# A change to a kernel

A Trainium2 kernel in raw Bass. Each change is traced through the code before it is run; then its result is given, and at the end why.

## The inputs

The reference program's inputs, by name, type and shape:

~~~text
x: float32 [8, 100, 512]
ctx_2048: float32 [8, 361, 512]
L0_attn_proj_in_w: float32 [512, 512]
L0_attn_proj_in_b: float32 [512]
L0_attn_proj_out_w: float32 [512, 512]
L0_attn_proj_out_b: float32 [512]
L0_attn_A: float32 [512, 16]
L0_attn_B_w: float32 [16, 512]
L0_attn_C_w: float32 [512, 16]
L0_attn_D_param: float32 [512]
L0_xattn_ln_w: float32 [512]
L0_xattn_ln_b: float32 [512]
L0_xattn_wq: float32 [2048, 512]
L0_xattn_wq_scale: float32 []
L0_xattn_q_in_scale: float32 [512]
L0_xattn_wqx: float32 [2048, 512]
L0_xattn_wqx_scale: float32 []
L0_xattn_qx_in_scale: float32 [512]
L0_xattn_wk: float32 [1024, 512]
L0_xattn_wk_scale: float32 []
L0_xattn_k_in_scale: float32 [512]
L0_xattn_wv: float32 [1024, 512]
L0_xattn_wv_scale: float32 []
L0_xattn_v_in_scale: float32 [512]
L0_xattn_w_kv_x: float32 [2048, 512]
L0_xattn_qln_w: float32 [128]
L0_xattn_qln_b: float32 [128]
L0_xattn_kln_w: float32 [128]
L0_xattn_kln_b: float32 [128]
L0_xattn_qxln_w: float32 [128]
L0_xattn_qxln_b: float32 [128]
L0_xattn_kxln_w: float32 [128]
L0_xattn_kxln_b: float32 [128]
L0_xattn_wproj: float32 [512, 4096]
L0_xattn_proj_w_scale: float32 []
L0_xattn_proj_in_scale: float32 []
L0_xattn_proj_smooth: float32 [4096]
L0_ffn_w1: float32 [2048, 512]
L0_ffn_b1: float32 [2048]
L0_ffn_w2: float32 [512, 2048]
L0_ffn_b2: float32 [512]
L1_attn_wq: float32 [512, 3072]
L1_attn_wkv_a: float32 [512, 192]
L1_attn_wkv_b: float32 [128, 4096]
L1_attn_wo: float32 [2048, 512]
L1_xattn_q_w: float32 [512, 512]
L1_xattn_q_b: float32 [512]
L1_xattn_k_w: float32 [512, 512]
L1_xattn_k_b: float32 [512]
L1_xattn_v_w: float32 [512, 512]
L1_xattn_v_b: float32 [512]
L1_xattn_k_img_w: float32 [512, 512]
L1_xattn_k_img_b: float32 [512]
L1_xattn_v_img_w: float32 [512, 512]
L1_xattn_v_img_b: float32 [512]
L1_xattn_o_w: float32 [512, 512]
L1_xattn_o_b: float32 [512]
L1_xattn_norm_q_w: float32 [512]
L1_xattn_norm_k_w: float32 [512]
L1_xattn_norm_k_img_w: float32 [512]
L1_ffn_w_gate_up: float32 [4096, 512]
L1_ffn_w_proj: float32 [512, 2048]
~~~

## The kernel

This version passes the check below. Parts that the changes do not touch are left out, as marked.

~~~python
import numpy as np
import concourse.bass as bass
from concourse import mybir
from contextlib import ExitStack
F32 = mybir.dt.float32
BF16 = mybir.dt.bfloat16
F32R = mybir.dt.float32r
I16 = mybir.dt.int16
ACT = mybir.ActivationFunctionType
ALU = mybir.AluOpType
AX_X = mybir.AxisListType.X
P = 128
B, T, D = 8, 100, 512
N = B * T
C = D // P
HALF = N // 2
TC = 361
S = 16
# ... lines 19 to 27 left out
PARAM_AT, _at = {}, 0
for _name, _w in PARAM_WIDTHS.items():
    PARAM_AT[_name] = _at
    _at += _w
NPARAM = _at
class Core:
# ... lines 34 to 38 left out
    def release(self):
        self.nc.clear_and_free_semaphores(self.held)
        self.nc.all_engine_barrier()
        self.held = []
def layer_norm(nc, core, tag, src, dst, eps, affine=None, fetch=None):
    QUARTER = N // 4
    with ExitStack() as ctx:
# ... lines 46 to 48 left out
        spare = ctx.enter_context(nc.sbuf_tensor(f"{tag}_spare", [P, 1], F32))
        mean_ready, cen_ready, sq_ready, var_ready, std_ready, inv_ready, scaled = (core.sem(f"{tag}_{n}") for n in (
            "mean_ready", "cen_ready", "sq_ready", "var_ready", "std_ready", "inv_ready", "scaled"))
        block = ctx.enter_context(nc.Block())
# ... lines 53 to 98 left out
class HalfNorm:
    def __init__(self, core, tag, src, dst, eps, mean_bank, var_banks, sem=None, row_sums=()):
        self.row_sums = row_sums
        self.core, self.src, self.dst, self.eps = core, src, dst, eps
# ... lines 103 to 166 left out
    def invert(self, dve, u, i):
        tok = self.tok(u, i)
        dve.wait_ge(self.std_ready, 2 * u + i + 1)
        dve.reciprocal(self.std[:, tok], self.std[:, tok]).then_inc(self.inv_ready, 1)
# ... lines 171 to 179 left out
def mixer_stage(nc, core, a, fetch):
    X = core.X
    with ExitStack() as ctx:
        def sb(name, shape, dt=F32):
            return ctx.enter_context(nc.sbuf_tensor(f"mix_{name}", shape, dt))
# ... lines 185 to 200 left out
        block = ctx.enter_context(nc.Block())
# ... lines 202 to 296 left out
        def _(act):
            act.dma_start(decay[:, :], a["mix_A"]).then_inc(sem["decay_in"], 16)
            act.dma_start(core.params[:, :], a["params"]).then_inc(sem["params_in"], 16)
# ... lines 300 to 392 left out
G = 8
TF_PIECE = 2 * C * F // (G * B)
# ... lines 395 to 398 left out
PARTS = 5
# ... lines 400 to 403 left out
CTX_SLOTS = 2
# ... lines 405 to 409 left out
def norm_quantise_stage(nc, core, a, tokens, w_raw, weights, w_vi, w_vt, early_in, ring_in, values, block):
    X, psum = core.X, core.psum
# ... lines 412 to 416 left out
    with ExitStack() as ctx:
        def sb(name, shape, dt=F32):
            return ctx.enter_context(nc.sbuf_tensor(f"nq_{name}", shape, dt))
# ... lines 420 to 424 left out
        edge = sb("edge", [P, C, B])
        w_sum, w_mean = sb("w_sum", [P, C, 6]), sb("w_mean", [P, C, 6])
        y, m = sb("y", [P, 2, C, HALF], BF16), sb("m", [P, 2, C, HALF], BF16)
        gain, shift, spare = sb("gain", [P, 4, C]), sb("shift", [P, 4, C]), sb("spare", [P, 1])
        stage = sb("stage", [P, STAGES, D])
# ... lines 430 to 437 stand in the diff
        def quarter_of(q):
            return slice(q * QUARTER, (q + 1) * QUARTER)
        def spread(t):
# ... lines 441 to 444 left out
        def _(sp):
            sp.dma_start(third[:, :, :], a["context"][2]).then_inc(ring_in[2], 16)
            for u, (b, i) in enumerate(V_UNITS):
                sp.wait_ge(S_["v_out"], u + 1)
                first = int(i == 2)
                sp.dma_start(values[b, i, first:rows_of(u)], stage[first:rows_of(u), u % STAGES, :]).then_inc(v_saved[u % STAGES], 16)
                if i == 2 and b + 3 != B:
                    sp.wait_ge(S_["edge"], b + 1)
                    if b + 3 < B:
                        sp.dma_start(slots[b % 3], a["context"][b + 3]).then_inc(ring_in[b % 3], 16)
                    else:
                        sp.dma_start(slots[b % 3], a["context"][b % 3]).then_inc(early_in["first_contexts"][b % 3], 16)
            u = len(V_UNITS)
            sp.wait_ge(S_["v_out"], u + 1)
            sp.dma_start(values[:, 2, 0, :], last_stage).then_inc(early_in["last_rows_saved"], 16)
# ... lines 460 to 462 left out
        def _(pe):
# ... lines 464 to 466 left out
            def value_unit(u):
# ... lines 468 to 471 left out
                if u >= RING:
                    pe.wait_ge(S_["v_out"], u - RING + 1)
# ... lines 474 to 478 left out
                mm.then_inc(S_["v_mm"], 1)
# ... lines 480 to 486 left out
            pe.wait_ge(S_["v_out"], u - RING + 1)
            pe.wait_ge(S_["edge"], B)
            for k in range(C):
                mm = pe.matmul(psum[0:B, 4 + u % RING, :], edge[:, k, :], w_vi[:, k, :],
                               start=(k == 0), stop=(k == C - 1))
            mm.then_inc(S_["v_mm"], 1)
        @block.scalar
# ... lines 494 to 500 stand in the diff
                                              scale=core.param("v_in", k))
                    last.then_inc(S_["w_scaled"], 1)
                    act.wait_ge(S_["w_scaled"], j + 1)
                    act.activation(weights.v3[:, 0, 0], w_raw[:, :, V_COL:V_COL + P], ACT.Copy).then_inc(S_["w_hi"], 1)
                    return
                own = slice(PART_COL[j], PART_COL[j] + P)
                for k in range(C):
                    last = act.activation(w_raw[:, k, own], w_raw[:, k, own], ACT.Identity, scale=core.param(PART_IN[j], k),
                                          bias=w_mean[:, k, PART_COL[j] // P:PART_COL[j] // P + 1])
                last.then_inc(S_["w_scaled"], 1)
                act.wait_ge(S_["w_scaled"], j + 1)
                act.activation(weights.two[:, 0, j], w_raw[:, :, own], ACT.Copy).then_inc(S_["w_hi"], 1)
# ... lines 513 to 519 stand in the diff
                for c in range(C):
                    last = act.activation(work[:, c, half_of(j % 2)], cen[:, c, half_of(h)], ACT.Identity,
                                          scale=gain[:, n, c:c + 1], bias=shift[:, n, c:c + 1])
                last.then_inc(S_["scaled"], 1)
            def values_out(u):
                act.wait_ge(S_["v_mm"], u + 1)
                if u == len(V_UNITS):
                    act.wait_ge(S_["quantised"], len(units))
                elif u >= STAGES:
                    act.wait_ge(v_saved[u % STAGES], 16 * (u // STAGES))
                act.activation(last_stage if u == len(V_UNITS) else stage[0:rows_of(u), u % STAGES, :], psum[0:rows_of(u), 4 + u % RING, :],
                               ACT.Copy).then_inc(S_["v_out"], 1)
# ... lines 532 to 550 left out
                    scale_weights(scale_weights_after[u])
                if u in scale_inputs_after:
                    scale_inputs(scale_inputs_after[u])
        @block.vector
# ... lines 555 to 562 stand in the diff
                    last = dve.scalar_tensor_tensor(w_mean[:, :, h], w_sum[:, :, h], -1.0 / P, core.params[:, at:at + C],
                                                    ALU.mult, ALU.mult)
                last.then_inc(S_["w_mean"], 1)
            def split_weights(j):
                dve.wait_ge(S_["w_hi"], j + 1)
                if j == PARTS:
                    wv = w_raw[:, :, V_COL:V_COL + P]
                    dve.tensor_tensor(wv, wv, weights.v3[:, 0, 0], ALU.subtract).then_inc(S_["v_rest"], 1)
                    dve.wait_ge(S_["v_rest"], 1)
                    dve.tensor_copy(weights.v3[:, 0, 1], wv).then_inc(S_["v_mid"], 1)
                    return
                dve.tensor_tensor(weights.two[:, 1, j], w_raw[:, :, PART_COL[j]:PART_COL[j] + P], weights.two[:, 0, j],
                                  ALU.subtract).then_inc(S_["w_lo"], 1)
            def norm_twice(h):
                dve.wait_ge(S_["all_ready"], h + 1)
                dve.reciprocal(all_inv[:, half_of(h)], all_std[:, half_of(h)]).then_inc(S_["inv_ready"], 1)
# ... lines 579 to 582 left out
            def quantise(j):
# ... lines 584 to 586 left out
                dve.wait_ge(S_["scaled"], j + 1)
                dve.tensor_scalar(y[:, r], t, FP8_MAX, -FP8_MAX, ALU.min, ALU.max).then_inc(S_["clip_done"], 1)
                dve.wait_ge(S_["clip_done"], j + 1)
                dve.tensor_scalar(m[:, r].bitcast(I16), y[:, r].bitcast(I16), EXPONENT_BITS, None,
                                  ALU.bitwise_and).then_inc(S_["exponent"], 1)
                dve.wait_ge(S_["exponent"], j + 1)
                dve.tensor_scalar(m[:, r], m[:, r], FP8_MIN_NORMAL, ROUND, ALU.max, ALU.mult).then_inc(S_["magic"], 1)
                dve.wait_ge(S_["magic"], j + 1)
                dve.tensor_tensor(t, y[:, r], m[:, r], ALU.add).then_inc(S_["summed"], 1)
                dve.wait_ge(S_["summed"], j + 1)
                dve.tensor_tensor(tokens(n)[:, :, half_of(h)], t, m[:, r], ALU.subtract).then_inc(S_["quantised"], 1)
            def residual(h):
                dve.wait_ge(S_["one_ready"], h + 1)
                dve.reciprocal(one_std[:, half_of(h)], one_std[:, half_of(h)]).then_inc(S_["one_inv"], 1)
                dve.wait_ge(S_["one_inv"], h + 1)
                dve.tensor_tensor(one_std[:, half_of(h)], one_std[:, half_of(h)], all_std[:, half_of(h)],
                                  ALU.mult).then_inc(S_["ratio"], 1)
                dve.wait_ge(S_["ratio"], h + 1)
# ... lines 605 to 608 left out
                    done, 1)
                dve.wait_ge(done, 2 * h + 1)
                dve.tensor_tensor(work[:, 0, half_of(h)], work[:, 0, half_of(h)], work[:, 1, half_of(h)], ALU.add).then_inc(
                    done, 1)
# ... lines 613 to 623 stand in the diff
                mean = psum[:, q // 2, (q % 2) * QUARTER:(q % 2 + 1) * QUARTER]
                dve.tensor_tensor(cen[:, :, quarter_of(q)], X[:, :, quarter_of(q)], spread(mean), ALU.subtract).then_inc(
                    S_["cen_ready"], 1)
            for h in range(2):
# ... lines 628 to 639 left out
        def _(pool):
            for b in range(B):
                pool.wait_ge(ring_in[b % 3], 16 * (b // 3 + 1))
                pool.tensor_copy(edge[:, :, b], slots[b % 3][:, :, TILES[2][0]]).then_inc(S_["edge"], 1)
            pool.wait_ge(S_["v_mid"], 1)
            pool.tensor_tensor(weights.v3[:, 0, 2], w_raw[:, :, V_COL:V_COL + P], weights.v3[:, 0, 1], ALU.subtract).then_inc(
                S_["v_low"], 1)
    return {"v_saved": v_saved, **{n: S_[n] for n in ("v_out", "quantised", "w_lo", "v_low")}}
def grouped_attention(nc, core, a, xqf, xqv, w_raw, weights, kv_raw, o_raw, yf, abs_sums, tern, last_rows_saved,
                      first_contexts, std_rows, quant, block):
    X, psum, ctxT, nrm, two, v3 = core.X, core.psum, core.ctx, tern.nrm, weights.two, weights.v3
    R2 = TILES[2][1]
    with ExitStack() as ctx:
        def sb(name, shape, dt=F32):
            return ctx.enter_context(nc.sbuf_tensor(f"qa_{name}", shape, dt))
# ... lines 655 to 665 left out
        w_sum, w_mean = sb("w_sum", [P, C]), sb("w_mean", [P, C])
# ... lines 667 to 679 left out
        S_ = {n: core.sem(f"qa_{n}") for n in (
            "measured",
            "w_in", "kv_in", "o_in", "sm_in", "scales",
            "w_sum", "w_mean", "w_scaled", "w_hi", "w_lo", "v_scaled", "v_hi", "v_rest", "v_mid", "v_low",
            "o_hi", "o_lo", "rsm_ready", "row_scale_in",
            "unit_mm", "raw_ready", "sq_ready", "hi_ready", "lo_ready", "var_mm", "rows_std", "inv_ready", "inv_saved", "inv_in",
            "scaled", "heads_ready", "v_mm", "v_out",
            "ctx_mm", "ctx_st", "stats_ready", "sd_ready", "recip_done",
            "rs_ready", "ctx_nrm", "tx_mm", "tx_out",
            "s_mm", "nm_ready", "exp_done", "rsum_ready", "prob_ready", "pt_mm",
            "pt_out_act", "pt_out_dve", "o_mm", "o_read", "y_clip", "y_exp", "y_magic", "y_sum",
            "catq_ready", "proj_mm", "proj_out")}
        def steps(step):
            for g in range(G):
# ... lines 694 to 698 left out
        UNITS = 2 * G * PARTS
# ... lines 700 to 717 left out
        def ends_half(n):
            return n % 4 == 3 and n + 1 < G * B
        def part_made(n, since):
            g, j = (n - since) // B, (n - since) % B
            return (g + 1, j) if n >= since and j <= PARTS and g + 1 < G else None
        @block.sync
        def _(sp):
# ... lines 725 to 728 left out
            def load(g, slot):
                if g == 0:
                    sp.dma_start(w_raw[:, :, :], a["qa_w"][1]).then_inc(S_["w_in"], 16)
                if not early(g, 1):
                    sp.wait_ge(S_["o_lo"], g * 4)
                sp.dma_start(o_raw[:, :, :], a["qa_o"][g]).then_inc(S_["o_in"], 16)
                if g + 1 < G:
                    sp.wait_ge(S_["ctx_mm"], max(1, g * B))
                    sp.dma_start(kv_raw[:, 1 - slot], a["qa_kv"][g + 1]).then_inc(S_["kv_in"], 16)
                    load_smooth(g + 1)
            def inverse_rows(m):
                sp.wait_ge(S_["inv_ready"], m + 1)
                sp.dma_start(std_rows[m], rows[:, (m % 4) * T:(m % 4 + 1) * T]).then_inc(S_["inv_saved"], 16)
                sp.wait_ge(S_["inv_saved"], 16 * m + 16)
                if m:
                    sp.wait_ge(S_["scaled"], m)
                sp.dma_start(inv[:, :, :], std_rows[m].unsqueeze(0).broadcast_to([P, PARTS, T])).then_inc(S_["inv_in"], 16)
            def step(g, s, b, n):
                if b == 0:
                    load(g, s)
                if n + 1 < G * B:
                    inverse_rows(n + 1)
                if n + 2 < G * B:
                    sp.wait_ge(S_["ctx_mm"], n + 1)
                    sp.dma_start(ctxT[:, n % 2], a["context"][(n + 2) % B]).then_inc(ctx_in[n % 2], 16)
                if b == 7 and g + 2 < G:
                    sp.wait_ge(S_["w_lo"], (g + 1) * PARTS)
                    sp.wait_ge(S_["v_low"], g + 1)
                    sp.dma_start(w_raw[:, :, :], a["qa_w"][g + 2]).then_inc(S_["w_in"], 16)
            sp.wait_ge(quant["v_low"], 1)
            sp.dma_start(row_scale[:, :], a["qa_wsc"]).then_inc(S_["row_scale_in"], 16)
            sp.dma_start(kv_raw[:, 0], a["qa_kv"][0]).then_inc(S_["kv_in"], 16)
            load_smooth(0)
            sp.wait_ge(last_rows_saved, 16)
            inverse_rows(0)
            steps(step)
            sp.wait_ge(S_["kv_in"], 16 * G)
            sp.wait_ge(S_["w_lo"], (G - 1) * PARTS)
            sp.wait_ge(S_["v_low"], G - 1)
            for j in range(tern.LEAD):
                tern.fetch(sp, a, j, tern.first[:, j, :])
        @block.tensor
        def _(pe):
            ident = core.ident
            def project_unit(u, chunks=range(C)):
                h, j = half_and_part(u)
                bank = bank_of(u)
                if chunks[0] == 0:
                    if h >= 2:
                        pe.wait_ge(S_["w_lo"], (h // 2 - 1) * PARTS + j + 1)
# ... lines 779 to 785 left out
                if chunks[-1] == C - 1:
                    mm.then_inc(S_["unit_mm"], 1)
# ... lines 788 to 798 left out
            def project_values(g, s, b, n):
                if b == 0 and g:
                    pe.wait_ge(S_["v_low"], g)
                if n:
                    pe.wait_ge(S_["v_out"], n)
# ... lines 804 to 807 left out
                mm.then_inc(S_["v_mm"], 1)
            def project_context(g, s, b, n):
# ... lines 810 to 813 left out
                if n < CTX_SLOTS:
                    pe.wait_ge(first_contexts[n], 16)
                else:
                    pe.wait_ge(ctx_in[n % 2], 16 * (n // 2))
                for i, (t0, rows) in enumerate(TILES):
                    if i == 2:
                        pe.wait_ge(S_["v_out"], n + 1)
# ... lines 821 to 824 left out
                mm.then_inc(S_["ctx_mm"], 1)
# ... lines 826 to 850 left out
            def weigh_values(b, n):
# ... lines 852 to 857 left out
                mm.then_inc(S_["o_mm"], 1)
            def project_out(g, quad, c, u, bank=4):
                if quad == 0:
                    pe.wait_ge(S_["o_lo"], g * 4 + c + 1)
                if c == 0:
                    pe.wait_ge(S_["catq_ready"], u + 4)
                if not early(u, 1) and bank == 4:
                    pe.wait_ge(S_["proj_out"], u)
# ... lines 866 to 869 left out
                mm.then_inc(S_["proj_mm"], 1)
# ... lines 871 to 922 left out
        def _(act):
# ... lines 924 to 936 left out
            def heads_out(n):
# ... lines 938 to 1037 left out
        def _(dve):
            def unit_out(u):
                h, j = half_and_part(u)
                dve.wait_ge(S_["unit_mm"], u + 1)
                if h >= 2:
                    dve.wait_ge(S_["scaled"], 4 * (h - 1))
# ... lines 1044 to 1053 left out
            def invert_rows(m):
                dve.wait_ge(S_["rows_std"], m // 4 + 1)
                own = rows[:, (m % 4) * T:(m % 4 + 1) * T]
                dve.reciprocal(own, own).then_inc(S_["inv_ready"], 1)
            def mean_of_weights(n):
# ... lines 1059 to 1066 left out
                dve.reduce_sum(w_sum[:, :], w_raw[:, :, own], AX_X).then_inc(S_["w_sum"], 1)
                dve.wait_ge(S_["w_sum"], u + 1)
                dve.scalar_tensor_tensor(w_mean[:, :], w_sum[:, :], -1.0 / P, core.params[:, at:at + C], ALU.mult,
                                         ALU.mult).then_inc(S_["w_mean"], 1)
            def low_weights(n):
# ... lines 1072 to 1075 left out
                if j == PARTS:
                    wv = w_raw[:, :, V_COL:V_COL + P]
                    dve.wait_ge(S_["v_hi"], g)
                    dve.tensor_tensor(wv, wv, v3[:, g % 2, 0], ALU.subtract).then_inc(S_["v_rest"], 1)
                    dve.wait_ge(S_["v_rest"], g)
                    dve.tensor_copy(v3[:, g % 2, 1], wv).then_inc(S_["v_mid"], 1)
                    return
                dve.wait_ge(S_["w_hi"], (g - 1) * PARTS + j + 1)
                dve.tensor_tensor(two[:, 1, j], w_raw[:, :, PART_COL[j]:PART_COL[j] + P], two[:, 0, j],
                                  ALU.subtract).then_inc(S_["w_lo"], 1)
            def split_o(g, c):
                if c == 0:
                    dve.wait_ge(S_["o_in"], g * 16 + 16)
                if not early(g, 1):
                    dve.wait_ge(S_["proj_mm"], (g - 1) * B + 5 + c)
                dve.tensor_copy(o2[:, 0, :, c * P:(c + 1) * P], o_raw[:, :, c * P:(c + 1) * P]).then_inc(S_["o_hi"], 1)
            def smooth_root(g, slot):
                dve.wait_ge(S_["sm_in"], g * 16 + 16)
                dve.reciprocal(rsm[:, slot, :], smooth[:, :]).then_inc(S_["rsm_ready"], 1)
            def values_out(b, n):
                dve.wait_ge(S_["v_mm"], n + 1)
                dve.tensor_scalar(v[:, b % 2, :], psum[0:T, 1, 256:256 + P], core.param("wv_scale")[0:T], None,
                                  ALU.mult).then_inc(S_["v_out"], 1)
            def context_stats(n):
                dve.wait_ge(S_["ctx_mm"], n + 1)
# ... lines 1101 to 1107 left out
            def normalise_keys(n):
                dve.wait_ge(S_["sd_ready"], n + 1)
                dve.reciprocal(sd[:, :], sd[:, :]).then_inc(S_["recip_done"], 1)
# ... lines 1111 to 1113 left out
            def maxima(n):
                dve.wait_ge(S_["s_mm"], n + 1)
                dve.reduce_max(nm[:, 0:2], psum[0:T, 6:8, 0:TC], AX_X, negate=True)
                dve.reduce_max(nm[:, 2:4], psum[0:T, 6:8, TC:TC + T], AX_X, negate=True).then_inc(S_["nm_ready"], 1)
            def normalise_probs(n):
                dve.wait_ge(S_["exp_done"], n + 1)
                dve.reciprocal(rsum[:, :], sums[:, :]).then_inc(S_["rsum_ready"], 1)
# ... lines 1121 to 1131 left out
            def read_out(g, s, b, n):
                if b == 0:
                    dve.wait_ge(S_["rsm_ready"], g + 1)
                dve.wait_ge(S_["o_mm"], n + 1)
                dve.tensor_tensor(yf[:, :, :], psum[:, 6, 0:4 * T].rearrange("p (j t) -> p j t", t=T),
                                  rsm[:, s, :].unsqueeze(2).broadcast_to([P, 4, T]), ALU.mult).then_inc(S_["o_read"], 1)
            def quantise(n):
                if not early(n, 1):
                    dve.wait_ge(S_["catq_ready"], n)
                dve.wait_ge(S_["o_read"], n + 1)
                dve.tensor_scalar(yb[:, :, :], yf[:, :, :], FP8_MAX, -FP8_MAX, ALU.min, ALU.max).then_inc(S_["y_clip"], 1)
# ... lines 1143 to 1148 left out
            def add_out(quad, c, u, bank=4):
                dve.wait_ge(S_["proj_mm"], u + 1)
                xs = X[:, c, quad * HALF:(quad + 1) * HALF]
                dve.scalar_tensor_tensor(xs, psum[:, bank, 0:HALF], out_scale[:, :], xs, ALU.mult, ALU.add).then_inc(
                    S_["proj_out"], 1)
            def step(g, s, b, n):
# ... lines 1155 to 1164 left out
                if n + 1 < G * B:
# ... lines 1166 to 1184 left out
                if b == B - 1 and g + 1 < G:
                    smooth_root(g + 1, 1 - s)
            dve.wait_ge(quant["v_out"], len(V_UNITS))
            for saved in quant["v_saved"]:
                dve.wait_ge(saved, 16 * (len(V_UNITS) // len(quant["v_saved"])))
# ... lines 1190 to 1203 left out
            dve.wait_ge(last_rows_saved, 16)
# ... lines 1205 to 1207 left out
            def thresholds():
                scale, half = core.scale, core.half
                dve.wait_ge(tern.all_sum, 1)
                dve.tensor_scalar(scale[:, :], psum[:, 4, 0:2], 1.0 / (D * F), 1e-8, ALU.mult, ALU.max).then_inc(
                    tern.scale_ready, 1)
                dve.wait_ge(tern.scale_ready, 1)
                for i in range(2):
                    for sign in range(2):
                        dve.tensor_scalar(half[:, 2 * i + sign:2 * i + sign + 1], scale[:, i:i + 1], 0.5 - sign, None,
                                          ALU.mult).then_inc(tern.half_ready, 1)
            steps(step)
            last = G * B - 1
# ... lines 1220 to 1224 left out
            dve.wait_ge(S_["measured"], G * B)
            dve.reduce_sum(core.total[:, :], abs_sums[:, :].rearrange("p (w n) -> p w n", w=2), AX_X).then_inc(tern.totalled, 2)
            probs_out(last)
            read_out(G - 1, 1, B - 1, last)
# ... lines 1229 to 1238 left out
        def _(pool):
            def scale_heads(n):
# ... lines 1241 to 1245 left out
                pool.tensor_tensor(heads[:, :, :], raw[:, h % 2, :, (n % 4) * T:(n % 4 + 1) * T], inv[:, :, :],
                                   ALU.mult).then_inc(S_["scaled"], 1)
# ... lines 1248 to 1255 left out
            def low_values(n):
                made = part_made(n, 2)
                if made and made[1] == PARTS:
                    g = made[0]
                    pool.wait_ge(S_["v_mid"], g)
                    pool.tensor_tensor(v3[:, g % 2, 2], w_raw[:, :, V_COL:V_COL + P], v3[:, g % 2, 1],
                                       ALU.subtract).then_inc(S_["v_low"], 1)
            def low_o(g, c):
                cols = slice(c * P, (c + 1) * P)
                pool.wait_ge(S_["o_hi"], g * 4 + c + 1)
                pool.tensor_tensor(o2[:, 1, :, cols], o_raw[:, :, cols], o2[:, 0, :, cols],
                                   ALU.subtract).then_inc(S_["o_lo"], 1)
            def round_off(b, n):
                pool.wait_ge(S_["y_magic"], n + 1)
                pool.tensor_tensor(yt[:, :, :], yb[:, :, :], ym[:, :, :], ALU.add).then_inc(S_["y_sum"], 1)
                if not early(n, B):
                    pool.wait_ge(S_["proj_mm"], n - b % 4 - 4)
                pool.wait_ge(S_["y_sum"], n + 1)
                pool.tensor_tensor(catq[b // 4][:, :, (b % 4) * T:(b % 4 + 1) * T], yt[:, :, :], ym[:, :, :],
                                   ALU.subtract).then_inc(S_["catq_ready"], 1)
# ... lines 1276 to 1282 left out
                for u in behind(n):
                    low_squares(u)
                if b >= C:
                    low_o(g, b - C)
# ... lines 1287 to 1292 stand in the diff
    c = (b + 2) % 4
    if b < 2:
        return g - 1, 0, c, n - OUT_LAG
    if b < OUT_LAG:
        return g - 1, 1, c, n - OUT_LAG
# ... lines 1298 to 1304 stand in the diff
        def sb(name, shape, dt=F32):
            return ctx.enter_context(nc.sbuf_tensor(f"tf_{name}", shape, dt))
        ring = sb("ring", [P, tern.SLOTS - tern.LEAD, 2 * D])
        w_up, w_down = sb("w_up", [P, C, F], F32R), sb("w_down", [P, FC, D], F32R)
        low_up, low_down = sb("low_up", [P, C, P], BF16), sb("low_down", [P, D], BF16)
        hid = sb("hid", [P, 2, HALF])
        h2 = sb("h2", [P, 2, 2, HALF], F32R)
        spare = sb("spare", [P, 1])
        parts = sb("parts", [P, 2, C, N], F32R)
# ... lines 1314 to 1320 stand in the diff
            return whole, whole[:, 0:D].rearrange("p (c o) -> p c o", c=C), whole[:, D:2 * D]
        def half_of(h):
            return slice(h * HALF, (h + 1) * HALF)
        def quarter(i):
            return slice(i * QUARTER, (i + 1) * QUARTER)
        def cols(j):
            return slice(j * P, (j + 1) * P)
        def last_mean_at(i):
# ... lines 1329 to 1334 stand in the diff
                    sp.wait_ge(S_["down_ready"], j - tern.SLOTS + 1)
                tern.fetch(sp, a, j, piece(j)[0])
            early.fetch(sp, a)
        @block.tensor
        def _(pe):
# ... lines 1340 to 1360 left out
            def keep_busy(count):
                for i in range(count):
                    pe.matmul(psum[:, 5, 0:HALF], core.ones[:, :], nrm.sq[:, 0, 0:HALF], start=True, stop=True)
            def mean_of_last(i):
# ... lines 1365 to 1370 stand in the diff
                hidden(at, 1)
                for j in range(FC):
                    last = down(at, j)
                    if j + 2 < FC:
# ... lines 1375 to 1382 left out
            pe.wait_ge(nrm.std_ready, 6)
# ... lines 1384 to 1391 left out
        def _(act):
            def high_parts(at, i):
                tok = nrm.tok(at, i)
                act.wait_ge(nrm.normed, 2 * at + i + 1)
                if i == 0:
                    act.activation(parts[:, 0, :, tok], X[:, :, tok], ACT.Copy)
# ... lines 1398 to 1403 stand in the diff
                for j in range(FC):
                    m, r = at * FC + j, j % 2
                    act.wait_ge(S_["h_mm"], m + 1)
                    act.activation(hid[:, r, :], psum[:, 4 + r, 0:HALF], ACT.Gelu,
# ... lines 1408 to 1427 left out
        def _(dve):
            def ternary_up(j):
                _, up, _ = piece(j)
                dve.wait_ge(tern.raw_in[j % tern.SLOTS], 16 * (j // tern.SLOTS + 1))
# ... lines 1432 to 1454 left out
            dve.wait_ge(tern.half_ready, 4)
# ... lines 1456 to 1498 left out
def gated_ffn_stage(nc, core, a, w, nrm, scratch, text_out, block):
    X, psum = core.X, core.psum
    with ExitStack() as ctx:
        def sb(name, shape, dt=F32):
            return ctx.enter_context(nc.sbuf_tensor(f"gf_{name}", shape, dt))
# ... lines 1504 to 1508 left out
        scaled = sb("scaled", [P, C, HALF])
        spare = sb("spare", [P, 1])
        S_ = {n: core.sem(f"gf_{n}") for n in (
            "zeroed", "part_hi", "part_lo", "h_mm", "gate_ready", "hid_ready", "hi_ready", "h2_ready", "y_all", "y_out",
            "sq_ready", "ssq_ready", "ssq_mm", "rms_ready", "inv_ready", "scaled_ready", "last_mean", "saved")}
# ... lines 1514 to 1521 left out
        def weights(j):
# ... lines 1523 to 1526 left out
        def _(sp):
            sp.wait_ge(text_out["proj_mm"], 2 * C)
# ... lines 1529 to 1534 left out
        def _(pe):
            def hidden(half, j):
# ... lines 1537 to 1539 left out
                for u in range(2):
# ... lines 1541 to 1547 left out
                    for part, k in by_part if first else by_row:
                        if first:
                            pe.wait_ge(S_["part_lo" if part else "part_hi"], half * C + k + 1)
                        mm = pe.matmul(hidden_bank(m, u), weights(j)[:, u, k * P:(k + 1) * P],
# ... lines 1552 to 1571 left out
            for half in range(2):
# ... lines 1573 to 1590 left out
                if half:
                    pe.wait_ge(nrm.std_ready, 6)
# ... lines 1593 to 1637 left out
        def _(dve):
# ... lines 1639 to 1642 left out
            def scale_by_rms(rows):
                for c in rows:
                    dve.tensor_tensor(scaled[:, c, :], psum[:, c, 0:HALF], rms[:, 0, :], ALU.mult).then_inc(
# ... lines 1646 to 1651 left out
            def scale_last_by_rms(i):
                tok = nrm.tok(3, i)
                dve.wait_ge(S_["rms_ready"], 2 + i + 1)
                dve.reciprocal(rms[:, 1, quarter(i)], rms[:, 1, quarter(i)]).then_inc(S_["inv_ready"], 1)
# ... lines 1656 to 1660 left out
                dve.tensor_tensor(X[:, :, tok], X[:, :, tok], scaled[:, :, quarter(i)], ALU.add).then_inc(S_["y_out"], 1)
# ... lines 1662 to 1737 left out
class LatentEarly:
    def __init__(self, nc, ctx):
        self.both = ctx.enter_context(nc.sbuf_tensor("la_w_both", [P, 2 * C * 2 * P], F32))
# ... lines 1741 to 1743 left out
        self.w_qt = ctx.enter_context(nc.sbuf_tensor("la_w_qt", [P, 4, D], F32))
        self.w_kt = ctx.enter_context(nc.sbuf_tensor("la_w_kt", [P, 4, LORA], F32))
# ... lines 1746 to 1751 left out
class TernaryEarly:
    LEAD, SLOTS = 3, 8
    def __init__(self, nc, core, w_raw):
        self.core = core
        self.first = w_raw[:, :, :].rearrange("p c o -> p (c o)").rearrange("p (s x) -> p s x", s=self.LEAD)
        self.nrm = HalfNorm(core, "tf_ln", core.X, core.X, 1e-5, (5, 7, 6, None), ((7, 7), (6, 6), (7, 7), (5, 6)),
                            nc.alloc_semaphore, [("mean", 2), ("var", 2)])
        (self.totalled, self.all_sum, self.scale_ready, self.half_ready) = self.sems = tuple(
            nc.alloc_semaphore(f"tf_{n}") for n in ("totalled", "all_sum", "scale_ready", "half_ready"))
# ... lines 1761 to 1776 left out
def latent_attention_stage(nc, core, a, Y, nrm, early, last, scratch, stored, block):
# ... lines 1778 to 1785 left out
    X, psum = core.X, core.psum
# ... lines 1787 to 1799 left out
    with ExitStack() as ctx:
        def sb(name, shape, dt=F32):
            return ctx.enter_context(nc.sbuf_tensor(f"la_{name}", shape, dt))
# ... lines 1803 to 1820 left out
        S_ = {n: core.sem(f"la_{n}") for n in (
            "tables_in", "values_in", "join_mm", "join_out", "lat_t", "lat_s_out", "lat_mm", "lat_out", "krot_parts", "krot_ready",
            "unit_mm", "act", "dve", "turned", "qrot_ready", "s_mm", "masked", "nm_ready", "exp_done", "rsum_ready",
            "prob_ready", "pt_mm", "pt_out", "o_mm", "o_out", "proj_mm", "proj_out", "copied",
            "gw_ready", "mag_ready", "sign_ready", "sum_mm", "scale_ready", "big_ready", "big_scale", "what_ready",
            "diff_ready", "made_ready")}
        S_.update(wa_in=early.wa_in, wrot_in=early.wrot_in, keys_in=early.keys_in)
# ... lines 1828 to 2220 left out
def image_text_projections(nc, core, a, Y, qn, kT, v, rms, values, early, last, scratch, stored, w_q, ctxT, made, latent,
                           block):
    X, psum = core.X, core.psum
    EPS = 1e-5
    groups = GROUPS
    with ExitStack() as ctx:
        def sb(name, shape, dt=F32):
            return ctx.enter_context(nc.sbuf_tensor(f"itp_{name}", shape, dt))
# ... lines 2229 to 2232 left out
        S_ = {n: core.sem(f"itp_{n}") for n in (
            "ln_summed", "mean_ready", "cen_ready", "ln_sq_ready", "sq_added", "var_ready", "std_ready", "ln_inv_ready", "ln_normed", "q_scaled",
            "w_q", "w_kt", "sq_ready", "inv_ready", "last_diff", "last_made")}
# ... lines 2236 to 2437 left out
def image_text_attention(nc, core, a, qn, kT, v, last_rms, oT, early, nrm, w_q, ring, made, block):
    X, psum = core.X, core.psum
# ... lines 2440 to 2443 left out
    with ExitStack() as ctx:
        def sb(name, shape, dt=F32):
            return ctx.enter_context(nc.sbuf_tensor(f"it_{name}", shape, dt))
        spare = sb("spare", [P, 1])
        vb = sb("vb", [P, C])
        nm, ratio = sb("nm", [T, 2, 4]), sb("ratio", [T, 2, 2])
# ... lines 2450 to 2456 left out
        o_raw = early.both[:, 0:C * T].rearrange("p (c t) -> p c t", c=C)
        S_ = {n: core.sem(f"it_{n}") for n in (
            "wo_in", "vb_ready", "s_mm", "nm_ready", "exp_done", "inv_ready", "ratio_ready", "text_ready", "turned",
            "pt_mm", "pt_out", "o_mm",
            "last_inv", "last_keys", "o_act", "rs_ready", "wide_ready", "r_out", "scaled", "o_out", "proj_mm", "proj_out")}
# ... lines 2462 to 2470 left out
        def _(pe):
# ... lines 2472 to 2487 left out
            def weigh(b, p):
# ... lines 2489 to 2498 left out
                if p == PAIRS - 1:
                    mm.then_inc(S_["o_mm"], 1)
# ... lines 2501 to 2525 left out
            def project(i):
                c, h = i % C, i // C
                if 2 <= i < C:
                    pe.wait_ge(S_["proj_out"], i - 1)
# ... lines 2530 to 2532 left out
                mm.then_inc(S_["proj_mm"], 1)
# ... lines 2534 to 2542 left out
            pe.wait_ge(S_["proj_out"], C)
# ... lines 2544 to 2549 left out
        def _(act):
            def result_out(b):
                act.wait_ge(S_["o_mm"], b + 1)
                if b:
                    act.wait_ge(S_["scaled"], b)
                act.activation(o_raw, psum[:, 6, 0:4 * T].rearrange("p (c t) -> p c t", t=T), ACT.Copy).then_inc(S_["o_act"], 1)
# ... lines 2556 to 2577 left out
        def _(dve):
# ... lines 2579 to 2583 left out
            def maxima(n):
# ... lines 2585 to 2590 left out
                dve.reduce_max(nm[:, r, 0:2], psum[0:T, 2 * r:2 * r + 2, 0:IMG], AX_X, negate=True)
                dve.reduce_max(nm[:, r, 2:4], psum[0:T, 2 * r:2 * r + 2, IMG:TC], AX_X, negate=True).then_inc(S_["nm_ready"], 1)
            def ratios(n):
# ... lines 2594 to 2597 left out
                dve.reciprocal(ratio[:, p % 2, :], sums[:, b % 2, 1, 2 * p:2 * p + 2]).then_inc(S_["inv_ready"], 1)
                dve.wait_ge(S_["inv_ready"], n + 1)
                dve.tensor_tensor(ratio[:, p % 2, :], ratio[:, p % 2, :], sums[:, b % 2, 0, 2 * p:2 * p + 2],
                                  ALU.mult).then_inc(S_["ratio_ready"], 1)
            def roots(b):
# ... lines 2603 to 2605 left out
                dve.reciprocal(rs[:, :], sums[:, b % 2, 0]).then_inc(S_["rs_ready"], 1)
# ... lines 2607 to 2620 left out
            v_b, v_img_b = (core.params[:, PARAM_AT[x]:PARAM_AT[x] + C] for x in ("v_b", "v_img_b"))
# ... lines 2622 to 2625 left out
            dve.reciprocal(last_rms, last_rms).then_inc(S_["last_inv"], 1)
# ... lines 2627 to 2639 left out
            def add_out(i):
                c, h = i % C, i // C
                dve.wait_ge(S_["proj_mm"], i + 1)
                xs = X[:, c, h * HALF:(h + 1) * HALF]
                dve.scalar_tensor_tensor(xs, project_bank(i), core.param("o_b", c), xs, ALU.add,
                                         ALU.add).then_inc(S_["proj_out"], 1)
            for i in range(C):
                add_out(i)
            dve.wait_ge(S_["proj_out"], C)
# ... lines 2649 to 2659 left out
        def _(pool):
            def scale_text(n):
# ... lines 2662 to 2664 left out
                pool.tensor_tensor(text, text, ratio[:, r, :].unsqueeze(2).broadcast_to([T, 2, TC - IMG]),
# ... lines 2666 to 2672 left out
            def finish(b):
                pool.wait_ge(S_["r_out"], b + 1)
                pool.wait_ge(S_["o_act"], b + 1)
                pool.tensor_tensor(r_all[:, :, :], o_raw, r_all[:, :, :], ALU.mult).then_inc(S_["scaled"], 1)
                pool.wait_ge(S_["scaled"], b + 1)
# ... lines 2678 to 2688 left out
    return {n: S_[n] for n in ("proj_mm", "proj_out")}
def build(nc, a):
    with ExitStack() as ctx:
        core = Core(nc)
        core.psum = ctx.enter_context(nc.psum_tensor("psum", [P, 8, 512], F32))
        core.bank = [core.psum[:, i, :] for i in range(8)]
        def sb(name, shape, dt=F32):
            return ctx.enter_context(nc.sbuf_tensor(name, shape, dt))
        core.X = sb("X", [P, C, N])
        core.room, core.norm_std = sb("room", [P, 2, C, N]), sb("norm_std", [P, N])
        core.room_at = lambda at, width: core.room[:, :, :, :].rearrange("p i c t -> p (i c t)")[:, at:at + width]
        core.keep = sb("keep", [P, 4 * HALF], F32R)
        core.params = sb("params", [P, NPARAM])
        core.ident, core.avg = sb("ident", [P, P]), sb("avg", [P, P])
        core.ones = sb("ones", [P, P])
        core.same64 = sb("same64", [P, P], BF16)
        consts = sb("consts", [P, 6])
        core.eps = {1e-5: consts[:, 0:1], 1e-6: consts[:, 1:2], 1.0: consts[:, 2:3],
                    float(np.finfo(np.float32).eps): consts[:, 3:4], -1.0: consts[:, 4:5], 1e-5 * 1e-5: consts[:, 5:6]}
        core.param = lambda name, c=0: core.params[:, PARAM_AT[name] + c:PARAM_AT[name] + c + 1]
        scratch = nc.dram_tensor("gf_ternary", (QUADS, 4, P, 3 * D), F32, kind="Internal").ap()
        values = nc.dram_tensor("it_values", (B, 3, P, D), F32, kind="Internal").ap()
        std_rows = nc.dram_tensor("qa_std_rows", (G * B, PARTS, T), F32, kind="Internal").ap()
        abs_sums = sb("tf_abs_sums", [P, G * B])
        core.total, core.scale, core.half = sb("tf_total", [P, 2]), sb("tf_scale", [P, 2]), sb("tf_half", [P, 4])
        middle = ctx.enter_context(ExitStack())
        early = LatentEarly(nc, middle)
# ... lines 2716 to 2721 stand in the diff
            o_raw = early.w_qt
            yf = early.w_kt[:, :, :].rearrange("p h l -> p (h l)")[:, 0:4 * T].rearrange("p (j t) -> p j t", t=T)
            w_vi = early.both[:, 0:2 * C * 256].rearrange("p (c o) -> p c o", c=C)
            early_in = {n: nc.alloc_semaphore(f"early_{n}_in") for n in ("values", "weights")}
            early_in["last_rows_saved"] = nc.alloc_semaphore("nq_last_rows_saved")
            early_in["first_contexts"] = [nc.alloc_semaphore(f"qa_first_context{r}") for r in range(CTX_SLOTS)]
            ring_in = [nc.alloc_semaphore(f"nq_context_in{r}") for r in range(CTX_SLOTS + 1)]
            def fetch_early(sp):
                sp.dma_start(w_vi, a["it_vi"]).then_inc(early_in["values"], 16)
                sp.dma_start(o_raw[:, :, :], a["it_vt"]).then_inc(early_in["values"], 16)
                sp.dma_start(w_raw[:, :, :], a["qa_w"][0]).then_inc(early_in["weights"], 16)
# ... lines 2733 to 2735 left out
            core.release()
            xqf = front.enter_context(nc.sbuf_tensor("qa_xqf", [P, 3, C, N], F32R))
            xqv = core.room_at(2 * PARTS * HALF, C * N // 2).bitcast(BF16).rearrange("p (c t) -> p c t", c=C)
# ... lines 2739 to 2755 stand in the diff
        stored = nc.alloc_semaphore("gf_stored")
        Y = core.room[:, 0]
        last = LastGated(nc, core, rest)
        block = ctx.enter_context(nc.Block())
        latent = latent_attention_stage(nc, core, a, Y, tern.nrm, early, last, scratch, stored, block)
        core.held += [stored, last.stored, last.image_keys_in, last.context_in]
        nrm = HalfNorm(core, "gf_ln", core.X, core.X, 1e-5, (6, 7, 7, 4), ((7, 7), (7, 7), (7, 7), (5, 6)),
                       nc.alloc_semaphore, [("mean", 0), ("var", 0), ("mean", 1), ("var", 1), ("mean", 2), ("var", 2)])
        text_out = image_text_stage(nc, core, a, Y, values, early, nrm, last, scratch, stored, latent, block)
        middle.close()
        core.held += nrm.sems
        w = ctx.enter_context(nc.sbuf_tensor("gf_w", [P, FC - 1, 3, D], F32R))
        gated_ffn_stage(nc, core, a, w, nrm, scratch, text_out, block)
    core.release()
# ... lines 2770 to 2798 left out
def ternary_pieces(*weights):
    return np.concatenate([w.reshape(-1, P, TF_PIECE) for w in weights])
# ... lines 2801 to 2803 left out
def lay_out(i):
# ... lines 2805 to 2826 left out
    return dict(
        x=k_major(x.T), params=np.ascontiguousarray(np.concatenate(packed, axis=1)),
# ... lines 2829 to 2848 left out
def kernel(**inputs):
# ... lines 2850 to 2853 left out
    aps = {n: nc.dram_tensor(f"in_{n}", v.shape, mybir.dt.from_np(v.dtype), kind="ExternalInput").ap()
           for n, v in arrays.items()}
    aps["out"] = nc.dram_tensor("out", (P, C, N), F32, kind="ExternalOutput").ap()
# ... lines 2857 to 2860 left out
~~~

## The check

Each version is built for the chip and then run in the instruction-level simulator with its race detector on. The run must end, and the outputs must be finite and agree with the reference within bounds. A version can fail by a data race, a semaphore race, a deadlock, NaN or inf, wrong values, a read of memory that it has not written, or a refusal by the build. The simulator fills memory that was never written with NaN and refuses most reads of bytes that still belong to an earlier tile.

## Change 1, to the kernel above

~~~diff
--- before.py
+++ after.py
@@ -430,8 +430,8 @@
         last_stage = core.norm_std[0:B, 0:D]
         S_ = {n: core.sem(f"nq_{n}") for n in (
             "x_added", "mean_ready", "cen_ready", "sq_ready", "sq_added", "var_ready", "all_ready", "one_ready", "inv_ready", "lno_ready",
-            "one_inv", "ratio", "in_recip", "gains", "scaled", "clip_done", "exponent", "magic", "summed", "quantised",
-            "w_sum", "w_mean", "w_scaled", "w_hi", "w_lo", "v_rest", "v_mid", "v_low", "edge", "v_mm", "v_out")}
+            "one_inv", "ratio", "gains", "scaled", "clip_done", "exponent", "magic", "summed", "quantised",
+            "w_mean", "w_scaled", "w_hi", "w_lo", "v_rest", "v_mid", "v_low", "edge", "v_mm", "v_out")}
         v_saved = [core.sem(f"nq_v_saved{r}") for r in range(STAGES)]
         def half_of(h):
             return slice(h * HALF, (h + 1) * HALF)
@@ -494,7 +494,7 @@
         def _(act):
             def scale_weights(j):
                 if j == 0:
-                    act.wait_ge(S_["w_mean"], 1)
+                    act.wait_ge(S_["w_mean"], 2)
                 if j == PARTS:
                     for k in range(C):
                         last = act.activation(w_raw[:, k, V_COL:V_COL + P], w_raw[:, k, V_COL:V_COL + P], ACT.Copy,
@@ -513,7 +513,7 @@
             def scale_inputs(j):
                 h, n = units[j]
                 if j == 0:
-                    act.wait_ge(S_["gains"], 2)
+                    act.wait_ge(S_["gains"], 6)
                 act.wait_ge(S_["lno_ready"], 2 * h + 2)
                 if j >= 2:
                     act.wait_ge(S_["quantised"], j - 1)
@@ -555,8 +555,8 @@
         def _(dve):
             def mean_of_weights():
                 dve.wait_ge(early_in["weights"], 16)
-                dve.reduce_sum(w_sum[:, :, :], w_raw[:, :, :].rearrange("p c (h o) -> p c h o", o=P), AX_X).then_inc(S_["w_sum"], 1)
-                dve.wait_ge(S_["w_sum"], 1)
+                dve.reduce_sum(w_sum[:, :, :], w_raw[:, :, :].rearrange("p c (h o) -> p c h o", o=P), AX_X).then_inc(S_["w_mean"], 1)
+                dve.wait_ge(S_["w_mean"], 1)
                 for j in range(PARTS):
                     h = PART_COL[j] // P
                     at = PARAM_AT[PART_IN[j]]
@@ -613,11 +613,11 @@
             for h in range(2):
                 add_rows(h, X, S_["x_added"])
             for n, kind in enumerate(KINDS):
-                dve.reciprocal(gain[:, n, :], core.params[:, PARAM_AT[kind]:PARAM_AT[kind] + C]).then_inc(S_["in_recip"], 1)
-            dve.wait_ge(S_["in_recip"], 4)
+                dve.reciprocal(gain[:, n, :], core.params[:, PARAM_AT[kind]:PARAM_AT[kind] + C]).then_inc(S_["gains"], 1)
+            dve.wait_ge(S_["gains"], 4)
             ln_w, ln_b = (core.params[:, PARAM_AT[x]:PARAM_AT[x] + C].unsqueeze(1).broadcast_to([P, 4, C]) for x in ("ln_w", "ln_b"))
             dve.tensor_tensor(shift[:, :, :], gain[:, :, :], ln_b, ALU.mult).then_inc(S_["gains"], 1)
-            dve.wait_ge(S_["gains"], 1)
+            dve.wait_ge(S_["gains"], 5)
             dve.tensor_tensor(gain[:, :, :], gain[:, :, :], ln_w, ALU.mult).then_inc(S_["gains"], 1)
             for q in range(4):
                 dve.wait_ge(S_["mean_ready"], q // 2 + 1)
@@ -1287,6 +1287,7 @@
             steps(step)
             round_off(B - 2, G * B - 2)
             round_off(B - 1, G * B - 1)
+    return {n: S_[n] for n in ("ctx_mm", "unit_mm", "proj_mm", "proj_out", "o_mm", "catq_ready", "measured")}
 OUT_LAG = 6
 LAST_BANKS = (0, 1, 2, 3)
 def out_chunk(g, b, n):
@@ -1298,7 +1299,7 @@
     return g, 0, c, n - OUT_LAG
 def before(g, s, b, n, lag):
     return (g, s, b - lag, n - lag) if b >= lag else (g - 1, 1 - s, b - lag + B, n - lag)
-def ternary_ffn_stage(nc, core, a, tern, early):
+def ternary_ffn_stage(nc, core, a, tern, early, heads_out, block):
     X, psum = core.X, core.psum
     LEAD, nrm, half = 2, tern.nrm, core.half
     with ExitStack() as ctx:
@@ -1314,7 +1315,6 @@
         S_ = {n: core.sem(f"tf_{n}") for n in (
             "part_hi", "part_lo", "last_mean", "up_low", "down_low", "up_ready", "down_ready", "h_mm", "hid_ready", "hi_ready", "h2_ready", "y_all", "y_out")}
         core.held += [*tern.sems, *tern.raw_in]
-        block = ctx.enter_context(nc.Block())
         def piece(j):
             r = j % tern.SLOTS
             whole = tern.first[:, r, :] if r < tern.LEAD else ring[:, r - tern.LEAD, :]
@@ -1329,6 +1329,7 @@
             return psum[:, (4, 7)[i], quarter(i)]
         @block.sync
         def _(sp):
+            sp.wait_ge(heads_out["ctx_mm"], G * B)
             for j in range(tern.LEAD, FC):
                 if j >= tern.SLOTS:
                     sp.wait_ge(S_["up_ready"], j - tern.SLOTS + 1)
@@ -1365,6 +1366,8 @@
                 for c in range(C):
                     mm = pe.matmul(last_mean_at(i), core.avg[:, :], X[:, c, nrm.tok(3, i)], start=(c == 0), stop=(c == C - 1))
                 mm.then_inc(S_["last_mean"], 1)
+            pe.wait_ge(heads_out["proj_out"], 2 * C * G)
+            pe.wait_ge(nrm.std_ready, 2)
             nrm.mean(pe, 1)
             for at in range(2):
                 hidden(at, 0)
@@ -1398,6 +1401,7 @@
                     return
                 for c in range(C):
                     act.activation(parts[:, 0, c, tok], X[:, c, tok], ACT.Copy).then_inc(S_["part_hi"], 1)
+            act.wait_ge(heads_out["proj_mm"], 2 * C * G)
             high_parts(0, 0)
             high_parts(0, 1)
             for at in range(2):
@@ -2716,6 +2720,7 @@
         lead = middle.enter_context(ExitStack())
         w_raw = lead.enter_context(nc.sbuf_tensor("qa_w_raw", [P, C, GW], F32))
         tern = TernaryEarly(nc, core, w_raw)
+        both = ctx.enter_context(ExitStack())
         with ExitStack() as front:
             core.ctx = front.enter_context(nc.sbuf_tensor("context", [P, CTX_SLOTS, C, TC], F32))
             kv_raw = early.both[:, 0:2 * C * 256].rearrange("p (s c o) -> p s c o", s=2, c=C)
@@ -2739,17 +2744,17 @@
             weights = GroupWeights(nc, front)
             def tokens(n):
                 return xqv if n == KINDS.index("v_in") else xqf[:, (0, 1, None, 2)[n]]
-            block = front.enter_context(nc.Block())
+            block = both.enter_context(nc.Block())
             quant = norm_quantise_stage(nc, core, a, tokens, w_raw, weights, w_vi, o_raw, early_in, ring_in, values, block)
             last_rows_saved, first_contexts = early_in.pop("last_rows_saved"), early_in.pop("first_contexts")
             core.held += early_in.values()
             core.held += ring_in
             core.held.append(last_rows_saved)
             core.held += first_contexts
-            grouped_attention(nc, core, a, xqf, xqv, w_raw, weights, kv_raw, o_raw, yf, abs_sums, tern, last_rows_saved,
-                              first_contexts, std_rows, quant, block)
-        core.release()
-        ternary_ffn_stage(nc, core, a, tern, early)
+            heads_out = grouped_attention(nc, core, a, xqf, xqv, w_raw, weights, kv_raw, o_raw, yf, abs_sums, tern,
+                                          last_rows_saved, first_contexts, std_rows, quant, block)
+        ternary_ffn_stage(nc, core, a, tern, early, heads_out, block)
+        both.close()
         core.release()
         lead.close()
         rest = middle.enter_context(ExitStack())
~~~

### Trace

1. Hunks in order.
 - nq names: `in_recip` and `w_sum` are dropped from `S_`.
 - nq ACT: `w_mean` is waited at 2, `gains` at 6.
 - nq DVE: the weight reduction increments `w_mean`; the four reciprocals increment `gains`; the DVE waits become 1, 4 and 5.
 - `grouped_attention` returns seven semaphores.
 - `ternary_ffn_stage` takes `heads_out` and `block`, and opens no Block of its own.
 - tf SP waits `ctx_mm` at `G * B`. tf PE waits `proj_out` at `2 * C * G` and `nrm.std_ready` at 2. tf ACT waits `proj_mm` at `2 * C * G`.
 - `build`: one Block in `both` spans three stages. The `core.release()` between attention and ternary FFN is gone, while `front` still closes there, so tf buffers reuse its bytes with no barrier.

2. `w_mean`. DVE runs `reduce_sum(...).then_inc(S_["w_mean"], 1)`, `wait_ge(S_["w_mean"], 1)`, five scalar_tensor_tensor, and `last.then_inc`. Values are 1, then 2. Only the reduction can meet the wait at 1, because the second increment is issued after it. ACT's wait at 2 needs the last mean. Each consumer has its own value, and the printed code holds no other wait on this name.

3. `gains`. Four kinds give 4; `wait_ge(4)` follows. The shift product makes 5; `wait_ge(5)` protects `gain` from being overwritten while it is read. The gain product makes 6. ACT at 6 sees both shift and gain. All six increments are from DVE. Could ACT start early on some mix? No: 6 is the total.

4. Scope of the return. It stands at function level after the `with`; `S_` is a local dictionary that outlives it, and the semaphores are freed only by `core.release()`, now after tf. All seven keys occur in the printed name list. tf uses three: `ctx_mm`, `proj_out`, `proj_mm`. The other four are unused, so their orderings must come through other chains.

5. Counts. `C` = 4, `G` = 8, `B` = 8. Context: one `ctx_mm` per n in 0..63, total 64 = `G * B`. Projection: 2 quads × 4 chunks × 8 groups = 64 = `2 * C * G`; `add_out` increments `proj_out` once per projection. All three new thresholds are reachable by the end of attention and none before its last instance. Each tf engine's new wait names work of the earlier stage queued ahead on its engine, so no cycle arises from these three.

6. SP and `ring`. `ring` holds 5 × 1024 × 4 = 20480 bytes, the first allocation of tf. The first of `front` is `context`, 2 × 4 × 361 × 4 = 11552 bytes; the next printed one is `qa_xqf`. Lines 2733 to 2735 are left out. On a stack layout `ring` covers context and 8928 bytes of xqf. `ctx_mm` at 64 means PE finished the last context projection, which orders the reads of `ctxT`. The context DMAs themselves completed before, since PE waits `ctx_in`.

7. Is xqf still read by a unit when `ctx_mm` reaches 64? PE reads n = 63 only after `ctx_in[1]` ≥ 16 × 31. SP issues that load in step n = 61, after `inverse_rows(62)`, whose wait is `inv_ready` ≥ 63. DVE's `invert_rows(62)` waits `rows_std` ≥ 62 // 4 + 1 = 16, which is the last of 16 halves. The units of half 15 are therefore through. For a middle trip, n = 29 needs rows_std 8 the same way. Besides this, the Trainium skill's PSUM page states that matmuls start and complete in program order. So the xqf reads precede the ring DMA.

8. Fetch slots. j = 0..2 go to `tern.first` in attention after `w_lo` and `v_low`. j = 3..7 go to ring slots 0..4, and j = 8 waits `up_ready` ≥ 1. Each `raw_in[j % 8]` is one semaphore per slot, so fills do not mix.

9. `early.fetch(sp, a)` refills `early.both`, `w_qt`, `w_kt`, aliases of `kv_raw`, `o_raw`, `yf`. Could it land while attention's last `quantise` reads `yf`? `F` stands in left-out lines, but the `j >= tern.SLOTS` branch has a purpose only with FC above 8. Then SP waits on `up_ready`, raised behind `ternary_up`, in tf's DVE code. DVE is a strict FIFO and has by then passed `read_out`, `quantise` and the `add_out` waits. `o_raw` readers reach DVE through `o_lo` → PE → `proj_mm`. Closed under that reading of FC.

10. DVE writing `w_up` over freed bytes. DVE is behind all its `add_out` calls, each with `proj_mm` ≥ u + 1, up to 64. PE's last projection waits `catq_ready`, so Pool's `yt`, `ym` and `catq` traffic is finished; `measured` ≥ 64 was awaited, so ACT's measuring writes are finished. Lines 1229 to 1238 are left out, though the 64 add_outs have to be issued for the counts to work in the passing version. Is DVE's own order sufficient for bytes only DVE touched? It need not be: data enters w_up only after DVE's own wait on `half_ready`, raised by its threshold products, and that wait covers the DVE work before them.

11. ACT writing `parts`. `act.wait_ge(heads_out["proj_mm"], 64)` precedes, then `high_parts` waits `nrm.normed` ≥ 1, a DVE product made from X after the final `add_out` of that range. In that tail, `parts` over attention buffers: DVE's readers of the bytes being written come before the `normed` count waited for, PE's before `proj_mm`, Pool's before `catq_ready`. `hid` waits `h_mm`, later still.

12. PE. `nrm.mean(pe, 1)` writes bank 7 (mean_bank (5, 7, 6, None)), while var of u = 0 is also bank 7 ((7, 7)). `std_ready` counts 2u + i + 1, so 2 means both standard deviations of u = 0 were taken from bank 7. It reads X of the next range; `proj_out` ≥ 64 covers all X writes. Does `std_ready` 2 depend on PE work queued later? tf's ACT begins with `high_parts(0, 0)` and `high_parts(0, 1)`, which need the two quarters of u = 0 normalised, so ACT's two square roots must stand ahead of them, in the attention tail. No cycle.

13. Other banks. Bank 4 held `psum[:, 4, 0:2]`, read by `thresholds` before `half_ready`; `hidden` needs the weights made after that on DVE. Banks 0 to 3 (`LAST_BANKS`) are read by `add_out`, closed by `proj_out`. Bank 5, the mean of u = 0, is consumed before `std_ready`.

14. Semaphore budget. Now live together: nq 29 plus `v_saved`, qa 60 plus 4, tf 13, tern 4 plus 8 plus the norm's, and the early ones. About 150 of 256 in hardware; the builder's own reservation is not printed. Two names were removed. No overrun appears from printed lines.

15. Space is unchanged: no buffer grows, and `both` holds only the Block.

16. Weighing. Both merged counters agree, the thresholds are exact totals, and each tf engine has a wait ahead of its first access to reused bytes or PSUM. The riskiest new access is SP's DMA into `ring` over context and xqf, closed by `sp.wait_ge(heads_out["ctx_mm"], G * B)` together with the `rows_std` chain of step 7. What remains is unseen tail code and early.fetch's dependence on FC. The forecast is a pass; a data race on reused bytes would be the likeliest failure.

Verdict before the run: it passes the check (chance of passing: 82 in 100).

### Result

The version passed the check. It also gave the right result on a Trainium2 chip.

## Why change 1 passed

A near version failed with a data race:

~~~text
PsumBankConflict: PSUM bank conflict (core 0): PE WRITE(psum) and the earlier Activation READ(psum) both use PSUM bank 7, partitions 0-31, and nothing orders them: the earlier instruction is Activation instruction #1573 and engine PE is only synchronized with Activation instructions through #1572.
Prior Instruction I-9126 : ACT Activation wait:S[tf_ln_var_ready]>=2 out=[dt.float32@norm_std_set+200:[[800, 128], [1, 200]]] in=[dt.float32@psum_set+3784:[[4096, 128], [1, 200]], dt.float32@consts_set:[[6, 128], [1, 1]], 1, 0] func=ActivationFunctionType.Sqrt  update:S[tf_ln_std_ready]++1
[cut]
~~~

From that version to this one:

~~~diff
--- before.py
+++ after.py
@@ -1368,4 +1368,5 @@
                 mm.then_inc(S_["last_mean"], 1)
             pe.wait_ge(heads_out["proj_out"], 2 * C * G)
+            pe.wait_ge(nrm.std_ready, 2)
             nrm.mean(pe, 1)
             for at in range(2):
~~~

The weakest place is bank 7 where ternary FFN work follows attention. Before the change `nrm.mean(pe, 1)` ran in a separate Block, after `core.release()` with its `all_engine_barrier()`. Both boundaries are gone, so PE runs on from attention into that mean.

The banks are `(5, 7, 6, None)` for the means and `((7, 7), ...)` for the variances. The mean of unit 1 therefore lands in the bank that holds the variances of unit 0. `pe.wait_ge(heads_out["proj_out"], 2 * C * G)` counts DVE additions into `X`; it does not cover ACT's second square root.

The near version lacks only `pe.wait_ge(nrm.std_ready, 2)`. Its message names the pair: a PE write to bank 7, and the ACT `Sqrt` waiting on `tf_ln_var_ready` >= 2. That reads 200 columns at 3784, which is 7 × 512 + 200, and itself updates `tf_ln_std_ready`. PE was synchronised only through #1572, the read is #1573. Waiting for 2 covers both roots.

The rule is the checker's message. The Trainium skill's PSUM page agrees: a TensorE write and a ScalarE read of one bank and quadrant at once raise `PSUM_COLLISION`. The near version on a chip: not run.

The trace in hindsight. Step 12 decided it: it found bank 7 in both tuples and read `std_ready` 2 as both deviations taken, which is the line the near version lacks. Recounted: 29, 60 and 13 semaphore names, 20480 − 11552 = 8928 bytes, `rows_std` 8 and 16, `gains` 4 + 1 + 1 = 6. Step 9 guessed that FC is above 8; step 10 and part of step 12 rested on left-out tail code. The pass settles that the new waits do not hang and that the checker saw no race on the reused bytes; it does not confirm FC.

To carry over. When a Block end and barrier between two stages are removed, list each PSUM bank that the later stage's first matmuls write, and check that the waits ahead of them cover the last access of every other engine to that bank, directly or through a chain; a wait on another engine's count may not cover it.
